# Order of the Pool engine's constant setup in a software-pipelined gated cross-attention and FP8 feed-forward kernel

A Trainium2 kernel in raw Bass, reviewed for correctness before it was run.

## The reference

~~~python
import numpy as np
import jax
import jax.numpy as jnp
def _softmax(x, axis=-1):
    return jax.nn.softmax(x, axis=axis)
def _gelu(x):
    return jax.nn.gelu(x, approximate=True)
def _silu(x):
    return jax.nn.silu(x)
def _sigmoid(x):
    return jax.nn.sigmoid(x)
def _layernorm(x, axis=-1, eps=1e-05):
    m = jnp.mean(x, axis=axis, keepdims=True)
    v = jnp.var(x, axis=axis, keepdims=True)
    return (x - m) / jnp.sqrt(v + eps)
def _scatter_add(tgt, idx, src, axis=0):
    return tgt.at[idx].add(src)
def _segment_sum(src, seg, n):
    return jax.ops.segment_sum(src, seg, n)
kernel_name = 'mk_flamingo_gated_d1_seqx_r4_f7bd2b'
def setup_inputs(seed: int=0):
    np.random.seed(seed)
    _w = jnp.asarray
    def _rec_inputs():
        import jax
        import jax.numpy as jnp
        _rk = jax.random.key(seed)
        x = 7.22e-05 + 1 * jax.random.normal(jax.random.fold_in(_rk, 1), (8, 256, 512), jnp.float32)
        _lenS = 256 - jax.random.randint(jax.random.fold_in(_rk, 7), (8,), 0, max(1, 256 // 4) + 1, jnp.int32)
        _lenS2 = 256 - jax.random.randint(jax.random.fold_in(_rk, 8), (8,), 0, max(1, 256 // 4) + 1, jnp.int32)
        _ctx_2048P = jax.random.normal(jax.random.fold_in(_rk, 11), (8, 16, 512), jnp.float32)
        _ctx_2048c = jax.random.dirichlet(jax.random.fold_in(_rk, 511), 0.3 * jnp.ones((16,), jnp.float32), (8, 256))
        _ctx_2048t = jnp.einsum('bsk,bkd->bsd', _ctx_2048c, _ctx_2048P)
        _ctx_2048t = _ctx_2048t * jax.lax.rsqrt(jnp.mean(jnp.square(_ctx_2048t)) + 1e-12) * 0.953939
        ctx_2048 = 4.13588e-05 + 0.999923 * (_ctx_2048t + 0.3 * jax.random.normal(jax.random.fold_in(_rk, 611), (8, 256, 512), jnp.float32))
        _g = jax.random.normal(jax.random.fold_in(_rk, 9001), (2, 1), jnp.float32)
        _g = jnp.sign(_g) * jnp.maximum(jnp.abs(_g), 1.0) + (_g == 0) * 1.0
        g_xattn = _g[0]
        g_ffn = _g[1]
        return (x, ctx_2048, g_xattn, g_ffn)
    x, ctx_2048, g_xattn, g_ffn = _rec_inputs()
    def _L0_xattn_setup():
        import jax, jax.numpy as jnp
        import numpy as np
        N_HEAD = 8
        key = jax.random.key(seed)
        k1, k2, k3 = jax.random.split(key, 3)
        B, D, L = (4, 256, 512)
        q = jax.random.normal(k1, (B, D, L), dtype=jnp.float32)
        k = jax.random.normal(k2, (B, D, L), dtype=jnp.float32)
        v = jax.random.normal(k3, (B, D, L), dtype=jnp.float32)
        gamma = jnp.ones((), dtype=jnp.float32)
        return {'q': q, 'k': k, 'v': v, 'gamma': gamma}
    _L0_xattn_all = _L0_xattn_setup()
    _L0_xattn_in = {k: v for k, v in _L0_xattn_all.items() if k in ('gamma',)}
    del _L0_xattn_all
    def _L0_ffn_setup():
        import jax, jax.numpy as jnp
        import numpy as np
        FP8 = jnp.float8_e4m3fn
        key = jax.random.key(seed)
        k1, k2 = jax.random.split(key)
        input1 = jax.random.normal(k1, (2, 1024, 512), dtype=jnp.float32)
        input2 = jax.random.normal(k2, (512, 512), dtype=jnp.float32)
        scale = jnp.array(0.5, dtype=jnp.float32)
        scale1 = jnp.array(0.5, dtype=jnp.float32)
        return {'input1': input1, 'input2': input2, 'scale': scale, 'scale1': scale1}
    _L0_ffn_all = _L0_ffn_setup()
    _L0_ffn_in = {k: v for k, v in _L0_ffn_all.items() if k in ('input2', 'scale', 'scale1')}
    del _L0_ffn_all
    return {'x': x, 'ctx_2048': ctx_2048, 'g_xattn': g_xattn, 'g_ffn': g_ffn, 'L0_xattn_gamma': _L0_xattn_in['gamma'], 'L0_ffn_input2': _L0_ffn_in['input2'], 'L0_ffn_scale': _L0_ffn_in['scale'], 'L0_ffn_scale1': _L0_ffn_in['scale1']}
def reference(x, ctx_2048, g_xattn, g_ffn, L0_xattn_gamma, L0_ffn_input2, L0_ffn_scale, L0_ffn_scale1):
    import jax
    import jax.numpy as jnp
    def _L0_xattn_ref(q, k, v, gamma):
        import jax, jax.numpy as jnp
        import numpy as np
        N_HEAD = 8
        B, Dq, Lq = q.shape
        Dv, Lk = (v.shape[-2], v.shape[-1])
        h = N_HEAD
        dq = Dq // h
        dv = Dv // h
        qh = q.reshape(B, h, dq, Lq)
        kh = k.reshape(B, h, dq, Lk)
        vh = v.reshape(B, h, dv, Lk)
        scale = 1.0 / jnp.sqrt(jnp.asarray(dq, dtype=q.dtype))
        qk = jnp.einsum('bhdq,bhdl->bhql', qh, kh) * scale
        sm = jax.nn.softmax(qk, axis=-1)
        ret = jnp.einsum('bhql,bhdl->bhdq', sm, vh)
        ret = ret.reshape(B, Dv, Lq)
        return gamma * ret
    def _L0_ffn_ref(input1, input2, scale, scale1):
        import jax, jax.numpy as jnp
        import numpy as np
        FP8 = jnp.float8_e4m3fn
        q1 = (input1 * scale).astype(FP8)
        q2 = (input2 * scale1).astype(FP8)
        d1 = q1.astype(jnp.float32) * (1.0 / scale)
        d2 = q2.astype(jnp.float32) * (1.0 / scale1)
        return jnp.einsum('bmk,kn->bmn', d1, d2)
    x = x + jnp.tanh(g_xattn[0]) * _L0_xattn_ref(_layernorm(x, axis=-1), ctx_2048, ctx_2048, L0_xattn_gamma)
    x = x + jnp.tanh(g_ffn[0]) * _L0_ffn_ref(_layernorm(x, axis=-1), L0_ffn_input2, L0_ffn_scale, L0_ffn_scale1)
    return x
_drawn_inputs = setup_inputs
def setup_inputs(seed=0):
    import zlib
    import numpy as np
    out = dict(_drawn_inputs(seed))
    spreads = {}
    factors = {}
    for name, (base, spread) in spreads.items():
        noise = np.random.default_rng([zlib.crc32(name.encode()), seed]).standard_normal(out[name].shape)
        drawn = base * np.exp(spread * noise) if base else spread * noise
        out[name] = jnp.asarray(drawn.astype(out[name].dtype))
    for name, factor in factors.items():
        out[name] = (out[name] * factor).astype(out[name].dtype)
    return out
~~~

## The kernel before

This version failed with a data race:

~~~text
RaceCondition: Serialization hazard (Pool instruction with Q7 core 6 writing SBUF partitions 96-111 then Pool instruction with Q7 core 0 writing SBUF partitions 96-111): the earlier instruction is Pool instruction #7 and engine Pool is only synchronized with Pool instructions through #4 when the current instruction issues; two Q7 cores both reading, or both writing, the same 16 SBUF partitions at the same time can corrupt data and hang the Pool engine (seen on trn2 hardware). Make the Pool engine wait for the earlier instruction's completion before it issues the current one.
Earlier instruction:
I-689 :  PL Memset out=[dt.float32@ones_set:[[32, 128], [1, 32]]] mode=Const constant=1065353216  update:S[constants_ready]++1
Current instruction:
I-690 :  PL Memset out=[dt.float32@k_stack_set+393216:[[4096, 1], [1, 4096]]] mode=Const constant=1065353216  update:S[constants_ready]++1
~~~

~~~python
from contextlib import ExitStack
import concourse.bass as bass
from concourse import mybir
F32 = mybir.dt.float32
F32R = mybir.dt.float32r
BF16 = mybir.dt.bfloat16
U32 = mybir.dt.uint32
ALU = mybir.AluOpType
ACT = mybir.ActivationFunctionType
AX = mybir.AxisListType.X
P = 128
L = 512
D = 32
IMAGES, CHANNELS = 8, 256
TILES = IMAGES * CHANNELS // P
HEADS_PER_TILE = P // D
PAIR = 2
STEPS = TILES * HEADS_PER_TILE // PAIR
CHUNKS = L // P
UNITS = PAIR * CHUNKS
SLOTS = 2 * HEADS_PER_TILE
ONES_ROW = 3 * D
LN_EPS = 1e-5
SM_SCALE = float(D) ** -0.5
DMA = 16
EXPONENT_BITS = 0x7F800000
ROUND_AT = 1.5 * 2.0 ** 20
ROUND_LEAST = ROUND_AT * 2.0 ** -6
FP8_MAX = 448.0
HUGE = 3.0e38
FIRST_STEP, LOOP_FIRST, LOOPS, LAST_STEP = -6, 10, 4, STEPS + 10
BODY = 4
def upto(eng, sem, count, i, per_loop):
    if i is None:
        if count > 0:
            eng.wait_ge(sem, count)
    else:
        assert count >= 0
        eng.wait_ge(sem, i * per_loop + count)
def runs(index, i, n, per_loop):
    if i is None:
        return 0 <= index < n
    assert index >= 0 and index + per_loop * (LOOPS - 1) < n
    return True
def steps(eng, step):
    for s in range(FIRST_STEP, LOOP_FIRST):
        step(s, None)
    with eng.Fori(0, LOOPS) as i:
        for s in range(LOOP_FIRST, LOOP_FIRST + BODY):
            step(s, i)
    for s in range(LOOP_FIRST + BODY * LOOPS, LAST_STEP):
        step(s, None)
def build(nc, x, ctx_in, g_xattn, g_ffn, gamma, w_in, scale_in, scale1_in, out):
    x_t = x.rearrange("b c l -> (b c) l").rearrange("(t p) l -> t p l", p=P)
    c_t = ctx_in.rearrange("b c l -> (b c) l").rearrange("(t p) l -> t p l", p=P)
    out_t = out.rearrange("b c l -> (b c) l").rearrange("(t p) l -> t p l", p=P)
    w_k = w_in.rearrange("(k p) n -> p k n", p=P)
    def tile_of(dram, t, i):
        return dram[t, :, :] if i is None else dram[bass.ds(i * 2 + t, 1), :, :].rearrange("a p l -> (a p) l")
    es = ExitStack()
    with es:
        def sb(name, shape, dt=F32):
            return es.enter_context(nc.sbuf_tensor(name, shape, dt))
        def pb(name):
            return es.enter_context(nc.psum_tensor(name, [P, L], F32))
        def sem(name):
            return es.enter_context(nc.semaphore(name))
        q_stack = sb("q_stack", [P, SLOTS, L], F32R)
        k_stack = sb("k_stack", [P, SLOTS, L], F32R)
        probs = sb("probs", [P, 2, HEADS_PER_TILE, CHUNKS, L])
        x_in = sb("x_in", [P, 2, L])
        c_in = sb("c_in", [P, 2, L])
        q_hi = sb("q_hi", [P, 2, L], F32R)
        q_lo = sb("q_lo", [P, 2, L], F32R)
        k_hi = sb("k_hi", [P, 2, L], F32R)
        k_lo = sb("k_lo", [P, 2, L], F32R)
        v_in = sb("v_in", [P, 2, L])
        v_t = sb("v_t", [P, 2, CHUNKS, P])
        o_sb = sb("o_sb", [P, 2, L])
        den_sb = sb("den_sb", [P, 2, L])
        inv_rows = sb("inv_rows", [HEADS_PER_TILE, 2, L])
        inv_sb = sb("inv_sb", [P, 2, L])
        x_res = sb("x_res", [P, 2, L])
        x1 = sb("x1", [P, 2, L])
        z = sb("z", [P, 2, L])
        magic = sb("magic", [P, 2, L])
        q8 = sb("q8", [P, 2, L], BF16)
        q8_t = sb("q8_t", [P, 2, CHUNKS, P], BF16)
        y_sb = sb("y_sb", [P, 2, L])
        den_col = sb("den_col", [P, 2, L * HEADS_PER_TILE // P])
        neg_max = sb("neg_max", [P, 2, UNITS])
        max_rows = sb("max_rows", [UNITS, 2, P])
        stats = sb("stats", [P, 4, nc.vector.BN_STATS_DIM])
        moments = sb("moments", [P, 4, 2])
        rstd = sb("rstd", [P, 4, 1])
        minus_half = sb("minus_half", [P, 1])
        eps = sb("eps", [P, 1])
        biggest = sb("biggest", [P, 2, 3])
        ffn_gain = sb("ffn_gain", [P, 2, 1])
        scalars = sb("scalars", [P, 5])
        gates = sb("gates", [P, 2])
        recips = sb("recips", [P, 2])
        att_gain = sb("att_gain", [P, 1])
        ffn_scale = sb("ffn_scale", [P, 2])
        w_f = sb("w_f", [P, CHUNKS, L])
        w_m = magic_w = sb("w_m", [P, L])
        w_n = sb("w_n", [P, L])
        w8 = sb("w8", [P, CHUNKS, L], BF16)
        ident = sb("ident", [P, P])
        ident16 = sb("ident16", [P, P], BF16)
        ones = sb("ones", [P, D])
        ps_st = [pb(f"ps_st{n}") for n in range(2)]
        ps_s = [pb(f"ps_s{n}") for n in range(2)]
        ps_o = pb("ps_o")
        ps_den = pb("ps_den")
        ps_small = pb("ps_small")
        ps_y = pb("ps_y")
        x_loaded = [sem(f"x_loaded{n}") for n in range(2)]
        c_loaded = [sem(f"c_loaded{n}") for n in range(2)]
        v_loaded = [sem(f"v_loaded{n}") for n in range(2)]
        res_loaded = [sem(f"res_loaded{n}") for n in range(2)]
        stacked = [sem(f"stacked{n}") for n in range(BODY)]
        max_stacked = [sem(f"max_stacked{n}") for n in range(BODY)]
        den_spread = sem("den_spread")
        inv_gathered = sem("inv_gathered")
        inv_broadcast = sem("inv_broadcast")
        stored = [sem(f"stored{n}") for n in range(2)]
        small_loaded = sem("small_loaded")
        w_loaded = sem("w_loaded")
        st_ready = sem("st_ready")
        s_ready = sem("s_ready")
        max_t_ready = sem("max_t_ready")
        v_t_ready = sem("v_t_ready")
        pv_done = sem("pv_done")
        q8_t_ready = sem("q8_t_ready")
        y_ready = sem("y_ready")
        probs_ready = sem("probs_ready")
        max_rows_ready = sem("max_rows_ready")
        v_t_saved = sem("v_t_saved")
        q8_t_saved = sem("q8_t_saved")
        o_saved = sem("o_saved")
        den_saved = sem("den_saved")
        k_hi_ready = sem("k_hi_ready")
        q_hi_ready = sem("q_hi_ready")
        gates_ready = sem("gates_ready")
        maxed = sem("maxed")
        stats_ready = sem("stats_ready")
        moments_ready = sem("moments_ready")
        q_normed = sem("q_normed")
        inv_ready = sem("inv_ready")
        x1_ready = sem("x1_ready")
        stats2_ready = sem("stats2_ready")
        moments2_ready = sem("moments2_ready")
        z_ready = sem("z_ready")
        exponent_ready = sem("exponent_ready")
        biggest_ready = sem("biggest_ready")
        gain_ready = sem("gain_ready")
        y_added = sem("y_added")
        weights_ready = sem("weights_ready")
        w_chain = sem("w_chain")
        ident16_ready = sem("ident16_ready")
        constants_ready = sem("constants_ready")
        ident_zeroed = sem("ident_zeroed")
        rstd_ready = sem("rstd_ready")
        rstd2_ready = sem("rstd2_ready")
        rstd2_scaled = sem("rstd2_scaled")
        k_lo_ready = sem("k_lo_ready")
        q_lo_ready = sem("q_lo_ready")
        o_normed = sem("o_normed")
        magic_ready = sem("magic_ready")
        rounded_up = sem("rounded_up")
        q8_ready = sem("q8_ready")
        var_ready = sem("var_ready")
        var2_ready = sem("var2_ready")
        block = es.enter_context(nc.Block())
        @block.sync
        def _(sp):
            for n, src in enumerate((g_xattn, g_ffn, gamma, scale_in, scale1_in)):
                sp.dma_start(scalars[:, n:n + 1], src.unsqueeze(0).to_broadcast([P, 1])).then_inc(small_loaded, DMA)
            def step(s, i):
                even, b4 = s % 2 == 0, s % BODY
                t = (s + 6) // 2
                if even and (i is None or t < TILES) and runs(t, i, TILES, 2):
                    upto(sp, q_normed, t - 1, i, 2)
                    sp.dma_start(x_in[:, t % 2, :], tile_of(x_t, t, i)).then_inc(x_loaded[t % 2], DMA)
                    upto(sp, k_hi_ready, t - 1, i, 2)
                    upto(sp, k_lo_ready, t - 1, i, 2)
                    sp.dma_start(c_in[:, t % 2, :], tile_of(c_t, t, i)).then_inc(c_loaded[t % 2], DMA)
                if s == FIRST_STEP + 2:
                    sp.dma_start(w_f[:, :, :], w_k).then_inc(w_loaded, DMA)
                if runs(s + 1, i, STEPS, BODY):
                    n = s + 1
                    upto(sp, max_rows_ready, n + 1, i, BODY)
                    slot = PAIR * (n % BODY)
                    sp.dma_start(q_stack[ONES_ROW:ONES_ROW + 1, slot:slot + PAIR, :].bitcast(F32),
                                 max_rows[:, n % 2, :]).then_inc(max_stacked[n % BODY], DMA)
                n = s + 3
                if runs(n, i, STEPS, BODY):
                    t = n // 2
                    upto(sp, st_ready, UNITS * (n - 3), i, UNITS * BODY)
                    for hi, lo, stack, hi_ready, lo_ready, second, third in (
                            (k_hi, k_lo, k_stack, k_hi_ready, k_lo_ready, "hi", "lo"),
                            (q_hi, q_lo, q_stack, q_hi_ready, q_lo_ready, "lo", "hi")):
                        upto(sp, hi_ready, t + 1, i, 2)
                        upto(sp, lo_ready, t + 1, i, 2)
                        for j in range(PAIR):
                            row = D * (PAIR * (n % 2) + j)
                            slot = PAIR * (n % BODY) + j
                            for place, part in enumerate(("hi", second, third)):
                                src = hi if part == "hi" else lo
                                sp.dma_start(stack[D * place:D * place + D, slot, :].bitcast(F32),
                                             src[row:row + D, t % 2, :].bitcast(F32)
                                             ).then_inc(stacked[n % BODY], DMA)
                t = (s + 1) // 2
                if not even and runs(t, i, TILES, 2):
                    upto(sp, v_t_ready, t - 1, i, 2)
                    sp.dma_start(v_in[:, t % 2, :], tile_of(c_t, t, i)).then_inc(v_loaded[t % 2], DMA)
                t = (s - 4) // 2
                if even and runs(t, i, TILES, 2):
                    upto(sp, x1_ready, t - 1, i, 2)
                    sp.dma_start(x_res[:, t % 2, :], tile_of(x_t, t, i)).then_inc(res_loaded[t % 2], DMA)
                    upto(sp, den_saved, t + 1, i, 2)
                    sp.dma_start(den_col[:, t % 2, :], den_sb[0:P:D, t % 2, :]).then_inc(den_spread, DMA)
                t = (s - 5) // 2
                if not even and runs(t, i, TILES, 2):
                    upto(sp, inv_ready, t + 1, i, 2)
                    sp.dma_start(inv_rows[:, t % 2, :], den_col[:, t % 2, :]).then_inc(inv_gathered, DMA)
                    upto(sp, inv_gathered, DMA * (t + 1), i, 2 * DMA)
                    upto(sp, o_normed, t - 1, i, 2)
                    sp.dma_start(inv_sb[:, t % 2, :], inv_rows[:, t % 2, :].unsqueeze(1).to_broadcast(
                        [HEADS_PER_TILE, D, L])).then_inc(inv_broadcast, DMA)
                t = (s - 10) // 2
                if even and runs(t, i, TILES, 2):
                    upto(sp, y_added, t + 1, i, 2)
                    sp.dma_start(tile_of(out_t, t, i), y_sb[:, t % 2, :]).then_inc(stored[t % 2], DMA)
            steps(sp, step)
            for n in range(2):
                sp.wait_ge(stored[n], DMA * TILES // 2)
        @block.gpsimd
        def _(pool):
            nc.gpsimd.memset(minus_half[:], -0.5).then_inc(constants_ready, 1)
            nc.gpsimd.memset(eps[:], LN_EPS).then_inc(constants_ready, 1)
            nc.gpsimd.memset(ones[:], 1.0).then_inc(constants_ready, 1)
            nc.gpsimd.memset(k_stack[ONES_ROW:ONES_ROW + 1, :, :].bitcast(F32), 1.0).then_inc(constants_ready, 1)
            nc.gpsimd.memset(ident[:], 0.0).then_inc(ident_zeroed, 1)
            pool.wait_ge(ident_zeroed, 1)
            nc.gpsimd.affine_select(out=ident[:], in_=ident[:], compare_op=ALU.not_equal, fill=1.0, base=0,
                                    pattern=[[-1, P]], channel_multiplier=1).then_inc(constants_ready, 1)
            pool.wait_ge(constants_ready, 5)
            pool.wait_ge(small_loaded, 5 * DMA)
            def inverse_deviation(eng_wait, count, i, n, var_sem, done):
                upto(pool, eng_wait, count, i, 2)
                nc.gpsimd.tensor_tensor(rstd[:, n, :], moments[:, n, 1:2], eps[:], ALU.add).then_inc(var_sem, 1)
                upto(pool, var_sem, count, i, 2)
                nc.gpsimd.tensor_tensor(rstd[:, n, :], rstd[:, n, :], minus_half[:], ALU.pow).then_inc(done, 1)
            def step(s, i):
                even = s % 2 == 0
                t = (s + 4) // 2
                if even and runs(t, i, TILES, 2):
                    inverse_deviation(moments_ready, t + 1, i, t % 2, var_ready, rstd_ready)
                    upto(pool, k_hi_ready, t + 1, i, 2)
                    for n in (2 * t - 4, 2 * t - 3):
                        upto(pool, stacked[n % BODY], DMA * 12 * (n // BODY + 1), i, DMA * 12)
                    nc.gpsimd.tensor_tensor(k_lo[:, t % 2, :], c_in[:, t % 2, :], k_hi[:, t % 2, :].bitcast(F32),
                                            ALU.subtract).then_inc(k_lo_ready, 1)
                    upto(pool, q_hi_ready, t + 1, i, 2)
                    nc.gpsimd.tensor_tensor(q_lo[:, t % 2, :], x_in[:, t % 2, :], q_hi[:, t % 2, :].bitcast(F32),
                                            ALU.subtract).then_inc(q_lo_ready, 1)
                t = (s - 6) // 2
                if even and runs(t, i, TILES, 2):
                    inverse_deviation(moments2_ready, t + 1, i, 2 + t % 2, var2_ready, rstd2_ready)
                    upto(pool, rstd2_ready, t + 1, i, 2)
                    nc.gpsimd.tensor_tensor(rstd[:, 2 + t % 2, :], rstd[:, 2 + t % 2, :], scalars[:, 3:4],
                                            ALU.mult).then_inc(rstd2_scaled, 1)
                t = (s - 7) // 2
                if not even and runs(t, i, TILES, 2):
                    m, zz = magic[:, t % 2, :], z[:, t % 2, :]
                    upto(pool, magic_ready, t + 1, i, 2)
                    nc.gpsimd.tensor_tensor(zz, zz, m, ALU.add).then_inc(rounded_up, 1)
                    upto(pool, rounded_up, t + 1, i, 2)
                    upto(pool, q8_t_ready, t - 1, i, 2)
                    upto(pool, biggest_ready, t - 1, i, 2)
                    nc.gpsimd.tensor_tensor(q8[:, t % 2, :], zz, m, ALU.subtract).then_inc(q8_ready, 1)
                t = (s - 5) // 2
                if not even and runs(t, i, TILES, 2):
                    upto(pool, o_saved, t + 1, i, 2)
                    upto(pool, inv_broadcast, DMA * (t + 1), i, 2 * DMA)
                    nc.gpsimd.tensor_tensor(o_sb[:, t % 2, :], o_sb[:, t % 2, :], inv_sb[:, t % 2, :],
                                            ALU.mult).then_inc(o_normed, 1)
            steps(pool, step)
        @block.scalar
        def _(act):
            act.wait_ge(small_loaded, 5 * DMA)
            nc.scalar.activation(gates[:], scalars[:, 0:2], ACT.Tanh).then_inc(gates_ready, 1)
            def step(s, i):
                even = s % 2 == 0
                def free_attention_banks():
                    t = (s - 4) // 2
                    if even and runs(t, i, TILES, 2):
                        upto(act, pv_done, t + 1, i, 2)
                        upto(act, x1_ready, t - 1, i, 2)
                        nc.scalar.copy(o_sb[:, t % 2, :], ps_o[:]).then_inc(o_saved, 1)
                        upto(act, den_spread, DMA * (t - 1), i, 2 * DMA)
                        nc.scalar.copy(den_sb[:, t % 2, :], ps_den[:]).then_inc(den_saved, 1)
                def save_max_rows():
                    n = s + 1
                    if runs(n, i, STEPS, BODY):
                        upto(act, max_t_ready, n + 1, i, BODY)
                        if i is not None or n >= 2:
                            upto(act, max_stacked[(n - 2) % BODY], DMA * ((n - 2) // BODY + 1), i, DMA)
                        nc.scalar.copy(max_rows[:, n % 2, :], ps_small[0:UNITS, 0:P]).then_inc(max_rows_ready, 1)
                def split_k():
                    t = (s + 4) // 2
                    if even and runs(t, i, TILES, 2):
                        upto(act, c_loaded[t % 2], DMA * (t // 2 + 1), i, DMA)
                        for n in (2 * t - 4, 2 * t - 3):
                            upto(act, stacked[n % BODY], DMA * 12 * (n // BODY + 1), i, DMA * 12)
                        nc.scalar.copy(k_hi[:, t % 2, :], c_in[:, t % 2, :]).then_inc(k_hi_ready, 1)
                def split_q():
                    t = (s + 4) // 2
                    if even and runs(t, i, TILES, 2):
                        upto(act, q_normed, t + 1, i, 2)
                        nc.scalar.copy(q_hi[:, t % 2, :], x_in[:, t % 2, :]).then_inc(q_hi_ready, 1)
                def save_v():
                    t = s // 2
                    if even and runs(t, i, TILES, 2):
                        upto(act, v_t_ready, t + 1, i, 2)
                        upto(act, pv_done, t - 1, i, 2)
                        nc.scalar.copy(v_t[:, t % 2, :, :], ps_small[:].rearrange("p (c r) -> p c r", c=CHUNKS)
                                       ).then_inc(v_t_saved, 1)
                def save_q8():
                    t = (s - 9) // 2
                    if not even and runs(t, i, TILES, 2):
                        upto(act, q8_t_ready, t + 1, i, 2)
                        upto(act, y_ready, t - 1, i, 2)
                        nc.scalar.copy(q8_t[:, t % 2, :, :], ps_small.ap().bitcast(BF16)[:, 0:L].rearrange(
                            "p (c r) -> p c r", c=CHUNKS)).then_inc(q8_t_saved, 1)
                def exponentials(u):
                    if runs(s, i, STEPS, BODY):
                        upto(act, st_ready, UNITS * s + u + 1, i, UNITS * BODY)
                        t = s // 2
                        if u == 0:
                            upto(act, pv_done, t - 1, i, 2)
                        nc.scalar.activation(probs[:, t % 2, PAIR * (s % 2) + u // CHUNKS, u % CHUNKS, :],
                                             ps_st[u % 2][:], ACT.Exp, scale=SM_SCALE).then_inc(probs_ready, 1)
                free_attention_banks()
                exponentials(0)
                save_max_rows()
                exponentials(1)
                split_k()
                exponentials(2)
                exponentials(3)
                split_q()
                exponentials(4)
                save_v()
                exponentials(5)
                save_q8()
                exponentials(6)
                exponentials(7)
            steps(act, step)
        @block.vector
        def _(dve):
            dve.wait_ge(constants_ready, 5)
            nc.vector.tensor_copy(ident16[:], ident[:]).then_inc(ident16_ready, 1)
            chain = [0]
            def link(ins):
                chain[0] += 1
                ins.then_inc(w_chain, 1)
                dve.wait_ge(w_chain, chain[0])
            def gains():
                dve.wait_ge(small_loaded, 5 * DMA)
                link(nc.vector.reciprocal(recips[:], scalars[:, 3:5]))
                dve.wait_ge(gates_ready, 1)
                nc.vector.tensor_scalar(att_gain[:], gates[:, 0:1], scalars[:, 2:3], None, ALU.mult)
                link(nc.vector.tensor_scalar(ffn_scale[:, 0:1], gates[:, 1:2], recips[:, 0:1], recips[:, 1:2],
                                             ALU.mult, ALU.mult))
            def round_weights(c):
                w = w_f[:, c, :]
                if c == 0:
                    dve.wait_ge(w_loaded, DMA)
                link(nc.vector.tensor_scalar(w, w, scalars[:, 4:5], None, ALU.mult))
                link(nc.vector.tensor_scalar(w_m[:].bitcast(U32), w.bitcast(U32), EXPONENT_BITS, None,
                                             ALU.bitwise_and))
                link(nc.vector.tensor_scalar(w_m[:], w_m[:], ROUND_AT, ROUND_LEAST, ALU.mult, ALU.max))
                link(nc.vector.tensor_tensor(w, w, w_m[:], ALU.add))
                link(nc.vector.tensor_tensor(w, w, w_m[:], ALU.subtract))
                link(nc.vector.tensor_tensor(w_n[:], w, w, ALU.mult))
                link(nc.vector.tensor_scalar(w_n[:], w_n[:], FP8_MAX * FP8_MAX, HUGE, ALU.is_gt, ALU.mult))
                link(nc.vector.tensor_scalar(w_n[:], w_n[:], HUGE, None, ALU.mult))
                link(nc.vector.tensor_tensor(w_n[:], w_n[:], w_n[:], ALU.subtract))
                nc.vector.tensor_tensor(w8[:, c, :], w, w_n[:], ALU.add).then_inc(weights_ready, 1)
                dve.wait_ge(weights_ready, c + 1)
            def step(s, i):
                even = s % 2 == 0
                def maximum(u):
                    n = s + 2
                    if runs(n, i, STEPS, BODY):
                        upto(dve, s_ready, UNITS * n + u + 1, i, UNITS * BODY)
                        if u == 0:
                            upto(dve, max_t_ready, n - 1, i, BODY)
                        nc.vector.tensor_reduce(neg_max[:, n % 2, u:u + 1], ps_s[u % 2][:], AX, ALU.max,
                                                negate=True).then_inc(maxed, 1)
                def measure_x():
                    t = (s + 4) // 2
                    if even and runs(t, i, TILES, 2):
                        upto(dve, x_loaded[t % 2], DMA * (t // 2 + 1), i, DMA)
                        nc.vector.bn_stats(stats[:, t % 2, :], x_in[:, t % 2, :]).then_inc(stats_ready, 1)
                        upto(dve, stats_ready, t + 1, i, 2)
                def moments_of_x():
                    t = (s + 4) // 2
                    if even and runs(t, i, TILES, 2):
                        nc.vector.bn_aggr(moments[:, t % 2, :], stats[:, t % 2, :]).then_inc(moments_ready, 1)
                def normalise_x():
                    t = (s + 4) // 2
                    if even and runs(t, i, TILES, 2):
                        upto(dve, rstd_ready, t + 1, i, 2)
                        nc.vector.tensor_scalar(x_in[:, t % 2, :], x_in[:, t % 2, :], moments[:, t % 2, 0:1],
                                                rstd[:, t % 2, :], ALU.subtract, ALU.mult).then_inc(q_normed, 1)
                def invert_sums():
                    t = (s - 5) // 2
                    if not even and runs(t, i, TILES, 2):
                        upto(dve, den_spread, DMA * (t + 1), i, 2 * DMA)
                        nc.vector.reciprocal(den_col[:, t % 2, :], den_col[:, t % 2, :]).then_inc(inv_ready, 1)
                def add_attention():
                    t = (s - 6) // 2
                    if even and runs(t, i, TILES, 2):
                        upto(dve, o_normed, t + 1, i, 2)
                        upto(dve, res_loaded[t % 2], DMA * (t // 2 + 1), i, DMA)
                        nc.vector.scalar_tensor_tensor(out=x1[:, t % 2, :], in0=o_sb[:, t % 2, :], scalar=att_gain[:],
                                                       in1=x_res[:, t % 2, :], op0=ALU.mult,
                                                       op1=ALU.add).then_inc(x1_ready, 1)
                        upto(dve, x1_ready, t + 1, i, 2)
                        nc.vector.bn_stats(stats[:, 2 + t % 2, :], x1[:, t % 2, :]).then_inc(stats2_ready, 1)
                        upto(dve, stats2_ready, t + 1, i, 2)
                def moments_of_x1():
                    t = (s - 6) // 2
                    if even and runs(t, i, TILES, 2):
                        nc.vector.bn_aggr(moments[:, 2 + t % 2, :], stats[:, 2 + t % 2, :]
                                          ).then_inc(moments2_ready, 1)
                def normalise_x1():
                    t = (s - 6) // 2
                    if even and runs(t, i, TILES, 2):
                        upto(dve, rstd2_scaled, t + 1, i, 2)
                        nc.vector.tensor_scalar(z[:, t % 2, :], x1[:, t % 2, :], moments[:, 2 + t % 2, 0:1],
                                                rstd[:, 2 + t % 2, :], ALU.subtract, ALU.mult).then_inc(z_ready, 1)
                        upto(dve, z_ready, t + 1, i, 2)
                        nc.vector.tensor_scalar(magic[:, t % 2, :].bitcast(U32), z[:, t % 2, :].bitcast(U32),
                                                EXPONENT_BITS, None, ALU.bitwise_and).then_inc(exponent_ready, 1)
                        upto(dve, exponent_ready, t + 1, i, 2)
                        nc.vector.tensor_scalar(magic[:, t % 2, :], magic[:, t % 2, :], ROUND_AT, ROUND_LEAST,
                                                ALU.mult, ALU.max).then_inc(magic_ready, 1)
                def gain_of_rows():
                    t = (s - 8) // 2
                    if even and runs(t, i, TILES, 2):
                        n = t % 2
                        upto(dve, q8_ready, t + 1, i, 2)
                        nc.vector.tensor_reduce(biggest[:, n, 0:1], q8[:, n, :], AX, ALU.max,
                                                apply_absolute_value=True).then_inc(biggest_ready, 1)
                        upto(dve, biggest_ready, t + 1, i, 2)
                        nc.vector.tensor_scalar(biggest[:, n, 1:2], biggest[:, n, 0:1], FP8_MAX, HUGE,
                                                ALU.is_gt, ALU.mult).then_inc(gain_ready, 1)
                        upto(dve, gain_ready, 3 * t + 1, i, 6)
                        nc.vector.tensor_scalar(biggest[:, n, 2:3], biggest[:, n, 1:2], HUGE, None,
                                                ALU.mult).then_inc(gain_ready, 1)
                        upto(dve, gain_ready, 3 * t + 2, i, 6)
                        nc.vector.scalar_tensor_tensor(out=ffn_gain[:, n, :], in0=biggest[:, n, 2:3],
                                                       scalar=biggest[:, n, 2:3], in1=ffn_scale[:, 0:1],
                                                       op0=ALU.subtract, op1=ALU.add).then_inc(gain_ready, 1)
                def add_product():
                    t = (s - 10) // 2
                    if even and runs(t, i, TILES, 2):
                        upto(dve, y_ready, t + 1, i, 2)
                        upto(dve, gain_ready, 3 * t + 3, i, 6)
                        upto(dve, stored[t % 2], DMA * (t // 2), i, DMA)
                        nc.vector.scalar_tensor_tensor(out=y_sb[:, t % 2, :], in0=ps_y[:], scalar=ffn_gain[:, t % 2, :],
                                                       in1=x1[:, t % 2, :], op0=ALU.mult,
                                                       op1=ALU.add).then_inc(y_added, 1)
                add_product()
                invert_sums()
                measure_x()
                maximum(0)
                moments_of_x()
                maximum(1)
                add_attention()
                maximum(2)
                moments_of_x1()
                normalise_x()
                maximum(3)
                maximum(4)
                normalise_x1()
                maximum(5)
                maximum(6)
                gain_of_rows()
                maximum(7)
                if s == 1:
                    gains()
                if s in (1, 2, 3, 5):
                    round_weights((1, 2, 3, 5).index(s))
            steps(dve, step)
        @block.tensor
        def _(pe):
            pe.wait_ge(constants_ready, 5)
            pe.wait_ge(ident16_ready, 1)
            def step(s, i):
                even = s % 2 == 0
                def scores_t(u):
                    if runs(s, i, STEPS, BODY):
                        slot, c = PAIR * (s % BODY) + u // CHUNKS, u % CHUNKS
                        if u == 0:
                            upto(pe, max_stacked[s % BODY], DMA * (s // BODY + 1), i, DMA)
                        upto(pe, probs_ready, UNITS * s + u - 1, i, UNITS * BODY)
                        nc.tensor.matmul(ps_st[u % 2][:], k_stack[0:ONES_ROW + 1, slot, c * P:(c + 1) * P],
                                         q_stack[0:ONES_ROW + 1, slot, :], start=True, stop=True
                                         ).then_inc(st_ready, 1)
                def scores(u):
                    n = s + 2
                    if runs(n, i, STEPS, BODY):
                        slot, c = PAIR * (n % BODY) + u // CHUNKS, u % CHUNKS
                        if u == 0:
                            upto(pe, stacked[n % BODY], DMA * 12 * (n // BODY + 1), i, DMA * 12)
                        upto(pe, maxed, UNITS * n + u - 1, i, UNITS * BODY)
                        nc.tensor.matmul(ps_s[u % 2][:], q_stack[0:ONES_ROW, slot, c * P:(c + 1) * P],
                                         k_stack[0:ONES_ROW, slot, :], start=True, stop=True).then_inc(s_ready, 1)
                def attend(g):
                    t, c = (s - 2) // 2, 2 * (s % 2) + g // 2
                    if runs(t, i, TILES, 2):
                        if g == 0 and even:
                            upto(pe, probs_ready, 2 * UNITS * (t + 1), i, 4 * UNITS)
                            upto(pe, v_t_saved, t + 1, i, 2)
                            upto(pe, o_saved, t, i, 2)
                            upto(pe, den_saved, t, i, 2)
                        for h in range(HEADS_PER_TILE):
                            rows = slice(D * h, D * h + D)
                            moving = probs[:, t % 2, h, c, :]
                            if g % 2 == 0:
                                last = nc.tensor.matmul(ps_o[rows, :], v_t[:, t % 2, c, rows], moving,
                                                        start=c == 0, stop=c == CHUNKS - 1)
                            else:
                                last = nc.tensor.matmul(ps_den[rows, :], ones[:], moving,
                                                        start=c == 0, stop=c == CHUNKS - 1)
                        if c == CHUNKS - 1 and g % 2 == 1:
                            last.then_inc(pv_done, 1)
                def transpose_max():
                    n = s + 1
                    if runs(n, i, STEPS, BODY):
                        upto(pe, maxed, UNITS * (n + 1), i, UNITS * BODY)
                        upto(pe, max_rows_ready, n, i, BODY)
                        if even:
                            upto(pe, q8_t_saved, (s - 10) // 2 + 1, i, 2)
                        else:
                            upto(pe, v_t_saved, (s - 1) // 2 + 1, i, 2)
                        nc.tensor.transpose(ps_small[0:UNITS, 0:P], neg_max[:, n % 2, :], ident[:]
                                            ).then_inc(max_t_ready, 1)
                def transpose_v():
                    t = s // 2
                    if even and runs(t, i, TILES, 2):
                        upto(pe, v_loaded[t % 2], DMA * (t // 2 + 1), i, DMA)
                        upto(pe, max_rows_ready, s + 2, i, BODY)
                        for c in range(CHUNKS):
                            last = nc.tensor.transpose(ps_small[:, c * P:(c + 1) * P],
                                                       v_in[:, t % 2, c * P:(c + 1) * P], ident[:])
                        last.then_inc(v_t_ready, 1)
                def transpose_q8():
                    t = (s - 9) // 2
                    if not even and runs(t, i, TILES, 2):
                        upto(pe, q8_ready, t + 1, i, 2)
                        upto(pe, max_rows_ready, min(s + 2, STEPS) if i is None else s + 2, i, BODY)
                        upto(pe, v_t_saved, min((s - 1) // 2 + 1, TILES) if i is None else (s - 1) // 2 + 1, i, 2)
                        upto(pe, q8_t_saved, t, i, 2)
                        for c in range(CHUNKS):
                            last = nc.tensor.transpose(ps_small.ap().bitcast(BF16)[:, c * P:(c + 1) * P],
                                                       q8[:, t % 2, c * P:(c + 1) * P], ident16[:])
                        last.then_inc(q8_t_ready, 1)
                def product():
                    t = (s - 9) // 2
                    if not even and runs(t, i, TILES, 2):
                        upto(pe, q8_t_saved, t + 1, i, 2)
                        upto(pe, y_added, t, i, 2)
                        if t == 0:
                            upto(pe, weights_ready, CHUNKS, None, 0)
                        for c in range(CHUNKS):
                            last = nc.tensor.matmul(ps_y[:], q8_t[:, t % 2, c, :], w8[:, c, :],
                                                    start=c == 0, stop=c == CHUNKS - 1)
                        last.then_inc(y_ready, 1)
                for u in range(UNITS):
                    scores_t(u)
                    scores(u)
                    if u == 0:
                        transpose_max()
                    if u % 2 == 1:
                        attend(u // 2)
                    if u == 2:
                        transpose_v()
                    if u == 3:
                        transpose_q8()
                    if u == 5:
                        product()
            steps(pe, step)
_INS = ["x", "ctx_2048", "g_xattn", "g_ffn", "L0_xattn_gamma", "L0_ffn_input2", "L0_ffn_scale", "L0_ffn_scale1"]
def kernel(**inputs):
    import numpy as _np
    import concourse.bacc as _bacc
    from concourse import mybir as _mybir
    from concourse.bass_utils import run_bass_kernel_spmd as _run
    nc = _bacc.Bacc("TRN2", target_bir_lowering=False, num_devices=1)
    arrays, args = {}, []
    for name in _INS:
        a = _np.ascontiguousarray(inputs[name])
        arrays[f"in_{name}"] = a
        args.append(nc.dram_tensor(f"in_{name}", a.shape, _mybir.dt.from_np(a.dtype), kind="ExternalInput").ap())
    args.append(nc.dram_tensor("out_x", (IMAGES, CHANNELS, L), F32, kind="ExternalOutput").ap())
    build(nc, *args)
    r = _run(nc, [arrays], core_ids=[0])
    return r.results[0]["out_x"]
~~~

## The change

The setup fills constants on Pool: the -0.5 exponent, the epsilon, a ones block, an identity matrix and a row of ones in `k_stack` that adds the negated row maximum inside the score matmul. The one-partition fill at row 96 is served by a different Q7 core from the full-height fills. It is therefore moved to the end and issued only after every earlier Pool fill has reported completion. Pool, DVE and PE still start on a count of five in `constants_ready`.

~~~diff
--- before.py
+++ after.py
@@ -240,13 +240,14 @@
         def _(pool):
             nc.gpsimd.memset(minus_half[:], -0.5).then_inc(constants_ready, 1)
             nc.gpsimd.memset(eps[:], LN_EPS).then_inc(constants_ready, 1)
             nc.gpsimd.memset(ones[:], 1.0).then_inc(constants_ready, 1)
-            nc.gpsimd.memset(k_stack[ONES_ROW:ONES_ROW + 1, :, :].bitcast(F32), 1.0).then_inc(constants_ready, 1)
             nc.gpsimd.memset(ident[:], 0.0).then_inc(ident_zeroed, 1)
             pool.wait_ge(ident_zeroed, 1)
             nc.gpsimd.affine_select(out=ident[:], in_=ident[:], compare_op=ALU.not_equal, fill=1.0, base=0,
                                     pattern=[[-1, P]], channel_multiplier=1).then_inc(constants_ready, 1)
+            pool.wait_ge(constants_ready, 4)
+            nc.gpsimd.memset(k_stack[ONES_ROW:ONES_ROW + 1, :, :].bitcast(F32), 1.0).then_inc(constants_ready, 1)
             pool.wait_ge(constants_ready, 5)
             pool.wait_ge(small_loaded, 5 * DMA)
             def inverse_deviation(eng_wait, count, i, n, var_sem, done):
                 upto(pool, eng_wait, count, i, 2)
~~~

## The check

The check is the build for the chip, then a run in the instruction-level simulator with its race detector on. The run must end, and the outputs must be finite and agree with the reference within bounds. The ways it can end:

A. it passes
B. a data race: two accesses to the same memory (SBUF, PSUM or DRAM) that nothing orders, a PSUM bank conflict among them
C. a semaphore race: a wait that different increments can meet, or an increment or clear that is not ordered with a wait and can change what the wait sees
D. deadlock or hang: instructions wait on each other for ever, whether the build finds the cycle, the simulator stops, or the run times out
E. NaN or inf turns up in an output or on the way
F. wrong values: finite, but they differ from the reference by more than the check allows
G. a read of memory that was never written or still holds another tile's data, or an access out of bounds
H. the build refuses the kernel: no space, an operand or instruction that the hardware rules do not allow, or a check of the builder such as low-precision accumulation
I. the chip stops the program with an error

## The review, before the run

**Changed code.** Three memsets (`minus_half`, `eps`, `ones`) and the `affine_select` give `constants_ready` exactly four increments before `pool.wait_ge(constants_ready, 4)`. No other increment can meet that wait. The `ident` memset is covered by `ident_zeroed`, so no Pool instruction is in flight when the row-96 memset issues.

That memset makes five, and Pool, DVE and PE all wait for 5. Every later Pool operand is 128 partitions from partition 0, so each Q7 core stays on its own 16 partitions. The Trainium skill's GPSIMD page says consecutive Pool instructions are no barrier between cores, and a semaphore wait is the remedy it names.

The old failure came in the setup, so the whole pipeline needs checking.

**Stacks.** The DMAs write rows 0–95 and, in `q_stack`, row 96. They never touch row 96 of `k_stack`. Slot reuse for n waits `st_ready >= 8*(n-3)`, which is all of `scores_t(n-4)`. `stacked` gets 12 DMAs of 16 per step, and waits ask for 192*(n//4+1). The next round on that semaphore follows `k_hi_ready`, `k_lo_ready` and `st_ready`, so early increments cannot fill a count.

**`x_in`.** The reload of tile t waits only `q_normed >= t-1`, though ACT and Pool also read the tile. One step earlier, SP's stacking of n=2t-4 waited `q_hi_ready` and `q_lo_ready >= t-1`. This is safe. `c_in` waits on both of its readers directly.

**`inv_rows`.** It is rewritten before the `o_normed` wait. However, `inv_ready(t)` follows DVE's `add_attention(t-1)`, which needed `o_normed >= t` and so a finished broadcast. `den_col` is covered by `inv_gathered`, and `den_sb` by `den_spread >= 16(t-1)`. Successive spreads are serialised through `inv_ready`.

**PSUM.** Eight banks are allocated. `ps_st` and `ps_s` reuse waits for unit u-2 through `8s+u-1` and `8n+u-1`. `ps_small` is handed among max, V and q8 by `max_rows_ready`, `v_t_saved` and `q8_t_saved`, with clamped tail counts of 32 and 16. `ps_o` and `ps_den` restart after `o_saved` and `den_saved`. The four heads occupy separate quadrants, so their `start` flags do not clear each other.

**Other double buffers.** `probs` and `v_t` wait `pv_done >= t-1`. `q8` waits for its transpose and its row maximum. `z` and `magic` are protected by `rstd2_scaled`, which follows Pool's earlier rounding. `y_sb` waits on `stored`.

**Trips.** The prologue covers s=-6..9, the loop 10..25 and the tail 26..41. Loop increments are 4 per step-indexed item and 2 per tile, and parities are preserved. The last store is t=15 at s=40, and each `stored` semaphore ends at 128.

**Deadlock.** The tightest chain on an even step is `normalise_x1` → Pool `rstd2_scaled` → `q_lo` → ACT `split_q` → `exponentials(3)` → PE `scores_t(3)`. PE gets there after only the early maxima, and `normalise_x` sits after `maximum(2)`, so there is no cycle. On odd steps `product` needs `save_q8`, which follows `exponentials(5)`. `scores_t(5)` has already been issued by then.

**Values and initialisation.** hi·hi + lo·hi + hi·lo recovers most of the rounding. Any rounding of the maximum row cancels between numerator and denominator. `ROUND_AT` times 2^E has spacing 2^(E-3), and the floor gives 2^-9, which matches e4m3. The overflow expressions give 0-0 for ordinary data. Every column read is written first. Rare FP8 rounding flips are the remaining numerical risk.

**Least trust.** In the tail, `add_product(t)` reads `x1[t%2]` and `add_attention(t+2)` then writes it, both on DVE. From s=30 on they are adjacent, and from s=28 on no self-wait separates them. This is a write after a read on an in-order queue, not a read of fresh data, so it should be accepted. Operand shapes and dtypes are unchanged from a version that reached race checking, so a build refusal is unlikely.

Chances: A 0.79, B 0.08, C 0.03, D 0.02, E 0.01, F 0.04, G 0.01, H 0.01, I 0.01.

Forecast: A

## The result

The version failed with a data race.

~~~text
RaceCondition: Single-core race (core 0)
WRITE(x1) without proper synchronization with prior op READ(x1) which is DVE instruction #460, but this WRITE is only synchronized with DVE instructions through #459.
Prior Instruction I-2357 : DVE TensorScalarPtr wait:S[stored1]>=64 out=[dt.float32@y_sb_set+512:[[1024, 128], [1, 512]]] in=[dt.float32@ps_y_set:[[512, 128], [1, 512]], dt.float32@ffn_gain_set+1:[[2, 128], [1, 1]], dt.float32@x1_set+512:[[1024, 128], [1, 512]]] op0=AluOpType.mult reverse0=False op1=AluOpType.add reverse1=False apply_transpose=False is_tensor_scalar_addr=False is_scalar_tensor_tensor=True is_tensor_tensor_scan=False negate_second_output=False  update:S[y_added]++1
Current Instruction I-2365 : DVE TensorScalarPtr wait:S[res_loaded1]>=96 out=[dt.float32@x1_set+512:[[1024, 128], [1, 512]]] in=[dt.float32@o_sb_set+512:[[1024, 128], [1, 512]], dt.float32@att_gain_set:[[1, 128], [1, 1]], dt.float32@x_res_set+512:[[1024, 128], [1, 512]]] op0=AluOpType.mult reverse0=False op1=AluOpType.add reverse1=False apply_transpose=False is_tensor_scalar_addr=False is_scalar_tensor_tensor=True is_tensor_tensor_scan=False negate_second_output=False  update:S[x1_ready]++1
Prior Instruction Traceback:
  File
~~~

## The repair

A later version passed the same check. Against the failing version:

~~~diff
--- before.py
+++ after.py
@@ -426,6 +426,7 @@
                     t = (s - 6) // 2
                     if even and runs(t, i, TILES, 2):
                         upto(dve, o_normed, t + 1, i, 2)
+                        upto(dve, y_added, t - 1, i, 2)
                         upto(dve, res_loaded[t % 2], DMA * (t // 2 + 1), i, DMA)
                         nc.vector.scalar_tensor_tensor(out=x1[:, t % 2, :], in0=o_sb[:, t % 2, :], scalar=att_gain[:],
                                                        in1=x_res[:, t % 2, :], op0=ALU.mult,
~~~

## Why

**The fault.** `add_product` and `add_attention` share `x1[:, t % 2, :]`. On an even step s, `add_product` handles tile (s-10)/2 and `add_attention` handles tile (s-6)/2. The two tiles differ by 2, so they use the same slot. `add_product` reads it through `in1=x1[:, t % 2, :]`, and `add_attention`, called later in the same step, overwrites it through `out=x1[:, t % 2, :]`. Before that write, `add_attention` waits on `o_normed` and `res_loaded` only. Neither says that the read has completed.

**Which step.** The message gives two counts.

- `stored1]>=64`: `DMA * (t // 2)` is 64 for t//2 = 4. The odd slot makes t = 9, so s = 28.
- `res_loaded1]>=96`: `DMA * (t // 2 + 1)` is 96 for t//2 = 5. The odd slot makes t = 11, again s = 28.

The loop ends at s = 25, so this is the unrolled tail.

**Why not earlier.** Between the two calls stands `measure_x`, which waits on its own result: `upto(dve, stats_ready, t + 1, i, 2)`. Its `bn_stats` is issued after `add_product`, so the wait also covers the read. `measure_x` handles tile (s+4)/2, and its last tile, 15, is at s = 26. At s = 28 it would be tile 16, which `runs` rejects, and the accidental ordering disappears.

**What is known at s = 28.** `maximum(0)` and `maximum(1)` still run, for n = 30. The PE's `scores(1)` waits for `maxed >= 8*30 + 1 - 1 = 240`, which is `maximum(7)` of n = 29 at s = 27. That was the last DVE instruction before `add_product(9)`. This agrees with "only synchronized with DVE instructions through #459" when the read is #460.

By the same code, tiles 12 to 15 at s = 30, 32, 34 and 36 lack the ordering too. The tool stopped at its first report, so that is not run.

**The repair.** `upto(dve, y_added, t - 1, i, 2)` makes tile t wait for t-1 increments. Only `add_product` raises `y_added`, once per tile, so t-1 increments mean that tiles 0 to t-2 are finished. For t = 11 the wait is for 10, which includes tile 9. For t = 0 and 1 no wait is emitted. The awaited instruction is issued earlier in the same step on the same engine, so the wait adds no cycle. It states the real dependency on every trip, so it is a cure in the checker's terms. The repaired version passed.

**Unrelated lines.** The change under review moved the row-96 memset behind `pool.wait_ge(constants_ready, 4)`. The earlier Pool hazard is not the one now reported, and the `x1` lines are the same before and after that change. The fault was already there; the earlier run had stopped in the setup.

**Not settled.** The runs do not show whether the simulated values were ever wrong; the report concerns ordering.

## On a chip

Nothing shown demonstrates harm on a chip. The Trainium skill's page "VectorE: DVE Perf Modes" says the pipeline drain is no data-visibility fence and measures stale same-engine reads after writes, but it gives no measurement for a write following an earlier instruction's read. By the code, two reductions separate the pair at s = 28 and no DVE instruction does from s = 30 on; the pages and runs neither show nor exclude real damage.

## The review in hindsight

The review found the exact place and forecast another letter. It wrote that `add_product(t)` reads `x1[t%2]`, that `add_attention(t+2)` then writes it, and that "from s=28 on no self-wait separates them". It then dismissed this: "This is a write after a read on an in-order queue, not a read of fresh data, so it should be accepted."

That step assumed, without a line to support it, that the checker takes program order on DVE as enough for a write after a read. The earlier failure was a hint against this, though not proof. It concerned two writes by different Pool cores, but it was worded by completion: "engine Pool is only synchronized with Pool instructions through #4 when the current instruction issues". It counted how far the engine was synchronized with its own earlier instructions, although they were in program order.

Applying that test to `add_attention(11)` would have shown the gap. Its `o_normed` and `res_loaded` waits do not follow `add_product(9)`, and the `maxed` chain reaches only `maximum(7)` of s = 27. The review listed this pair under least trust, yet B received 0.08.

## What to carry to other kernels

For each buffer that one engine reads in one instruction and rewrites in a later one, find the semaphore wait or explicit drain that proves the read complete; the race checker here did not accept program order on DVE for a write after a read. In a software pipeline, repeat that check in the drain steps, where stages drop out and can take along the self-waits that ordered others by accident. When a run stops at an early hazard, the code after it is unproven, so a fix to the setup says nothing about the main pipeline.
